# Scratch storage for the weight-norm pass of a fused attention and FFN kernel with hand-placed semaphores

A Trainium2 kernel in raw Bass, reviewed for correctness before it was run.

## The reference

~~~python
import numpy as np
import jax
import jax.numpy as jnp
def _softmax(x, axis=-1):
    return jax.nn.softmax(x, axis=axis)
def _gelu(x):
    return jax.nn.gelu(x, approximate=True)
def _silu(x):
    return jax.nn.silu(x)
def _sigmoid(x):
    return jax.nn.sigmoid(x)
def _layernorm(x, axis=-1, eps=1e-05):
    m = jnp.mean(x, axis=axis, keepdims=True)
    v = jnp.var(x, axis=axis, keepdims=True)
    return (x - m) / jnp.sqrt(v + eps)
def _scatter_add(tgt, idx, src, axis=0):
    return tgt.at[idx].add(src)
def _segment_sum(src, seg, n):
    return jax.ops.segment_sum(src, seg, n)
kernel_name = 'mk_seq_preln_d1_jaxref_r4_d8db09'
def setup_inputs(seed: int=0):
    np.random.seed(seed)
    _w = jnp.asarray
    def _L0_attn_setup():
        import jax, jax.numpy as jnp
        import numpy as np
        B, T, D_MODEL = (4, 1024, 512)
        D_LATENT = 128
        D_COMP = 64
        THETA = 10000.0
        LN_EPS = 1e-05
        def _rope_tables(seq_len: int, dim: int):
            inv_freq = 1.0 / THETA ** (jnp.arange(0, dim, 2, dtype=jnp.float32) / dim)
            freqs = jnp.arange(seq_len, dtype=jnp.float32)[:, None] * inv_freq[None, :]
            cos = jnp.concatenate([jnp.cos(freqs), jnp.cos(freqs)], axis=-1)
            sin = jnp.concatenate([jnp.sin(freqs), jnp.sin(freqs)], axis=-1)
            return (cos, sin)
        def _rotate_half(x):
            x1, x2 = jnp.split(x, 2, axis=-1)
            return jnp.concatenate([-x2, x1], axis=-1)
        key = jax.random.key(seed)
        ks = jax.random.split(key, 8)
        s = 0.02
        return {'x': jax.random.normal(ks[0], (B, T, D_MODEL), dtype=jnp.float32), 'W_to_kv': jax.random.normal(ks[1], (D_LATENT, D_MODEL), dtype=jnp.float32) * s, 'W_compress': jax.random.normal(ks[2], (D_COMP, D_LATENT), dtype=jnp.float32) * s, 'ln_gamma': jnp.ones((D_COMP,), dtype=jnp.float32), 'ln_beta': jnp.zeros((D_COMP,), dtype=jnp.float32), 'W_q_comp': jax.random.normal(ks[3], (D_COMP, D_COMP), dtype=jnp.float32) * s, 'W_kv_comp': jax.random.normal(ks[4], (2 * D_COMP, D_COMP), dtype=jnp.float32) * s, 'W_comp2lat': jax.random.normal(ks[5], (D_LATENT, D_COMP), dtype=jnp.float32) * s, 'W_out_res': jnp.zeros((D_MODEL, D_LATENT), dtype=jnp.float32), 'b_out_res': jnp.zeros((D_MODEL,), dtype=jnp.float32)}
    _L0_attn_in = _L0_attn_setup()
    def _L0_ffn_setup():
        import jax, jax.numpy as jnp
        import numpy as np
        B, S, D, H = (4, 512, 512, 2048)
        def fwht(x):
            orig_shape = x.shape
            n = orig_shape[-1]
            x = x.reshape(-1, n)
            h = 1
            while h < n:
                xb = x.reshape(-1, n // (2 * h), 2, h)
                a = xb[:, :, 0, :]
                b = xb[:, :, 1, :]
                x = jnp.stack([a + b, a - b], axis=2).reshape(-1, n)
                h *= 2
            scale = jnp.asarray(1.0 / np.sqrt(n), dtype=x.dtype)
            return (x * scale).reshape(orig_shape)
        key = jax.random.key(seed)
        kx, k1, k2, k3 = jax.random.split(key, 4)
        x = jax.random.normal(kx, (B, S, D), dtype=jnp.float32)
        W1 = jax.random.normal(k1, (H, D), dtype=jnp.float32) * (1.0 / np.sqrt(D))
        W2 = jax.random.normal(k2, (D, H), dtype=jnp.float32) * (1.0 / np.sqrt(H))
        W3 = jax.random.normal(k3, (H, D), dtype=jnp.float32) * (1.0 / np.sqrt(D))
        return {'x': x, 'W1': W1, 'W2': W2, 'W3': W3}
    _L0_ffn_in = _L0_ffn_setup()
    _d = {'L0_attn_x': _L0_attn_in['x'], 'L0_attn_W_to_kv': _L0_attn_in['W_to_kv'], 'L0_attn_W_compress': _L0_attn_in['W_compress'], 'L0_attn_ln_gamma': _L0_attn_in['ln_gamma'], 'L0_attn_ln_beta': _L0_attn_in['ln_beta'], 'L0_attn_W_q_comp': _L0_attn_in['W_q_comp'], 'L0_attn_W_kv_comp': _L0_attn_in['W_kv_comp'], 'L0_attn_W_comp2lat': _L0_attn_in['W_comp2lat'], 'L0_attn_W_out_res': _L0_attn_in['W_out_res'], 'L0_attn_b_out_res': _L0_attn_in['b_out_res'], 'L0_ffn_W1': _L0_ffn_in['W1'], 'L0_ffn_W2': _L0_ffn_in['W2'], 'L0_ffn_W3': _L0_ffn_in['W3']}
    _x0 = _d['L0_attn_x']
    _d['L0_attn_x'] = jax.random.normal(jax.random.fold_in(jax.random.key(seed), 1), (8, 1024, 512), dtype=_x0.dtype)
    del _x0
    return _d
def reference(L0_attn_x, L0_attn_W_to_kv, L0_attn_W_compress, L0_attn_ln_gamma, L0_attn_ln_beta, L0_attn_W_q_comp, L0_attn_W_kv_comp, L0_attn_W_comp2lat, L0_attn_W_out_res, L0_attn_b_out_res, L0_ffn_W1, L0_ffn_W2, L0_ffn_W3):
    def _L0_attn_ref(x, W_to_kv, W_compress, ln_gamma, ln_beta, W_q_comp, W_kv_comp, W_comp2lat, W_out_res, b_out_res):
        import jax, jax.numpy as jnp
        import numpy as np
        B, T, D_MODEL = (4, 1024, 512)
        D_LATENT = 128
        D_COMP = 64
        THETA = 10000.0
        LN_EPS = 1e-05
        def _rope_tables(seq_len: int, dim: int):
            inv_freq = 1.0 / THETA ** (jnp.arange(0, dim, 2, dtype=jnp.float32) / dim)
            freqs = jnp.arange(seq_len, dtype=jnp.float32)[:, None] * inv_freq[None, :]
            cos = jnp.concatenate([jnp.cos(freqs), jnp.cos(freqs)], axis=-1)
            sin = jnp.concatenate([jnp.sin(freqs), jnp.sin(freqs)], axis=-1)
            return (cos, sin)
        def _rotate_half(x):
            x1, x2 = jnp.split(x, 2, axis=-1)
            return jnp.concatenate([-x2, x1], axis=-1)
        Bx, Tx, _ = x.shape
        dc = W_compress.shape[0]
        kv_latent = x @ W_to_kv.T
        c = kv_latent @ W_compress.T
        mu = jnp.mean(c, axis=-1, keepdims=True)
        var = jnp.mean((c - mu) ** 2, axis=-1, keepdims=True)
        ch = (c - mu) * jax.lax.rsqrt(var + LN_EPS) * ln_gamma + ln_beta
        q = ch @ W_q_comp.T
        kv = ch @ W_kv_comp.T
        k, v = jnp.split(kv, 2, axis=-1)
        cos, sin = _rope_tables(Tx, dc)
        q = q * cos + _rotate_half(q) * sin
        k = k * cos + _rotate_half(k) * sin
        scale = 1.0 / jnp.sqrt(jnp.float32(dc))
        scores = jnp.einsum('btd,bsd->bts', q, k) * scale
        causal = jnp.tril(jnp.ones((Tx, Tx), dtype=bool))
        scores = jnp.where(causal[None], scores, jnp.float32(-1e+30))
        attn = jax.nn.softmax(scores, axis=-1)
        o = jnp.einsum('bts,bsd->btd', attn, v)
        z = o @ W_comp2lat.T
        out = z @ W_to_kv + z @ W_out_res.T + b_out_res
        return out
    def _L0_ffn_ref(x, W1, W2, W3):
        import jax, jax.numpy as jnp
        import numpy as np
        B, S, D, H = (4, 512, 512, 2048)
        def fwht(x):
            orig_shape = x.shape
            n = orig_shape[-1]
            x = x.reshape(-1, n)
            h = 1
            while h < n:
                xb = x.reshape(-1, n // (2 * h), 2, h)
                a = xb[:, :, 0, :]
                b = xb[:, :, 1, :]
                x = jnp.stack([a + b, a - b], axis=2).reshape(-1, n)
                h *= 2
            scale = jnp.asarray(1.0 / np.sqrt(n), dtype=x.dtype)
            return (x * scale).reshape(orig_shape)
        up_gate = jnp.einsum('bsd,hd->bsh', x, W1)
        up_lin = jnp.einsum('bsd,hd->bsh', x, W3)
        hidden = jax.nn.silu(up_gate) * up_lin
        hidden = fwht(hidden)
        out = jnp.einsum('bsh,dh->bsd', hidden, W2)
        return out
    x = L0_attn_x
    x = x + _L0_attn_ref(_layernorm(x, axis=-1), L0_attn_W_to_kv, L0_attn_W_compress, L0_attn_ln_gamma, L0_attn_ln_beta, L0_attn_W_q_comp, L0_attn_W_kv_comp, L0_attn_W_comp2lat, L0_attn_W_out_res, L0_attn_b_out_res)
    x = x + _L0_ffn_ref(_layernorm(x, axis=-1), L0_ffn_W1, L0_ffn_W2, L0_ffn_W3)
    return x
_drawn_inputs = setup_inputs
def setup_inputs(seed=0):
    import zlib
    import numpy as np
    out = dict(_drawn_inputs(seed))
    spreads = {'L0_attn_ln_gamma': (1.0, 0.6),
     'L0_attn_ln_beta': (0.0, 0.8),
     'L0_attn_W_out_res': (0.0, 0.8),
     'L0_attn_b_out_res': (0.0, 0.8)}
    factors = {'L0_attn_W_to_kv': 8.0,
     'L0_attn_W_compress': 8.0,
     'L0_attn_W_q_comp': 8.0,
     'L0_attn_W_kv_comp': 8.0,
     'L0_attn_W_comp2lat': 8.0}
    for name, (base, spread) in spreads.items():
        noise = np.random.default_rng([zlib.crc32(name.encode()), seed]).standard_normal(out[name].shape)
        drawn = base * np.exp(spread * noise) if base else spread * noise
        out[name] = jnp.asarray(drawn.astype(out[name].dtype))
    for name, factor in factors.items():
        out[name] = (out[name] * factor).astype(out[name].dtype)
    return out
~~~

## The kernel before

This version failed with a data race:

~~~text
RaceCondition: Single-core race (core 0)
WRITE(Ph) without proper synchronization with prior op READ(Ph) which is PE instruction #102, but this WRITE is only synchronized with PE instructions through #101.
Prior Instruction I-632 :  PE Matmult wait:S[act]>=19 out=[dt.float32@PG_set+8:[[512, 128], [1, 1]]] in=[dt.bfloat16@one1_set:[[1, 128], [1, 1]], dt.bfloat16@Ph_set:[[1024, 128], [1, 128]]] start_tensor_calc=True stop_tensor_calc=True tile_size=(128, 128) tile_position=(0, 0) 
Current Instruction I-21516 : ACT Activation wait:S[act]>=20 out=[dt.float16@Ph_set:[[1024, 128], [1, 128]]] in=[dt.float32@PB_set:[[1024, 128], [1, 128]], 0, 4096, 0] func=ActivationFunctionType.Copy  update:S[act]++1
~~~

~~~python
from contextlib import ExitStack
import numpy as np
import concourse.bass as bass
from concourse import mybir
F32 = mybir.dt.float32
F32R = mybir.dt.float32r
F16 = mybir.dt.float16
BF16 = mybir.dt.bfloat16
I32 = mybir.dt.int32
ALU = mybir.AluOpType
ACT = mybir.ActivationFunctionType
AX = mybir.AxisListType
NC = 16
NH = 16
EPS = 1e-5
WTK, WCT, WQ, WK, WV, WCL, WOR, GB, BIAS, NSM = 0, 512, 576, 640, 704, 832, 896, 1408, 1410, 1922
HAD, IDN, IDD, MSK, NCST = 0, 128, 256, 320, 576
class Program:
    ENG = ("tensor", "vector", "scalar", "gpsimd", "sync")
    def __init__(self, nc, ctx):
        self.nc, self.ctx = nc, ctx
        self.queue = {e: [] for e in self.ENG}
        self.sems, self.count = {}, {}
    def sem(self, name):
        if name not in self.sems:
            self.sems[name] = self.ctx.enter_context(self.nc.semaphore(name))
            self.count[name] = 0
        return self.sems[name]
    def put(self, eng, fn, waits, sem, by=1):
        self.sem(sem)
        self.count[sem] += by
        self.queue[eng].append((fn, [w for w in waits if w is not None], sem, by))
        return sem, self.count[sem]
    def play(self, eng_name, eng):
        seen = {}
        for fn, waits, sem, by in self.queue[eng_name]:
            for s, v in waits:
                if seen.get(s, 0) < v:
                    eng.wait_ge(self.sems[s], v)
                    seen[s] = v
            fn(eng).then_inc(self.sems[sem], by)
def build_kernel(nc, x, xT, w13, w2, small, cst, tab, out):
    with ExitStack() as ctx:
        P = Program(nc, ctx)
        def sb(name, shape, dt):
            return ctx.enter_context(nc.sbuf_tensor(name, shape, dt))
        WA = sb("WA", [128, NH * 2048], F16)
        W2 = sb("W2s", [128, NH, 2, 512], F16)
        ring = sb("ring", [128, 8, 512], F32)
        xnT = [sb(f"xnT{i}", [128, 2, 4, 512], F16) for i in range(2)]
        sil = sb("sil", [128, 512], F32)
        hd = sb("hd", [128, 512], F32)
        hT = sb("hT", [128, 2, 2, 512], F16)
        cosT = sb("cosT", [128, 1024], F32)
        sinT = sb("sinT", [128, 1024], F32)
        Q = sb("Q", [128, 512], F32R)
        Kh = sb("Kh", [128, 1024], F32R)
        Kl = sb("Kl", [128, 1024], F32R)
        V = sb("V", [128, 8, 128], F16)
        xraw = sb("xraw", [128, 2, 512], F32)
        xh = sb("xh", [128, 512], F32R)
        xl = sb("xl", [128, 512], F32R)
        VT = sb("VT", [128, 512], F32R)
        xs = sb("xs", [128, 512], F32)
        xnp = sb("xnp", [128, 2, 512], F16)
        PB = sb("PB", [128, 1024], F32)
        Ph = sb("Ph", [128, 1024], F16)
        Pl = sb("Pl", [128, 1024], F16)
        PT = sb("PT", [128, 2, 1024], F16)
        oh = sb("oh", [128, 128], F32R)
        ol = sb("ol", [128, 128], F32R)
        Mh = sb("Mh", [128, 512], F32R)
        Ml = sb("Ml", [128, 512], F32R)
        bb = sb("bb", [128, 512], F32)
        Wc = sb("Wc", [128, 4, 128], F32R)
        Wph = sb("Wph", [128, 4, 128], F32R)
        Wpl = sb("Wpl", [128, 4, 128], F32R)
        cs = sb("cst_s", [128, NCST], F32)
        id16 = sb("id16", [128, 128], F16)
        idbf = sb("idbf", [128, 128], BF16)
        one1 = sb("one1", [128, 1], BF16)
        srow = sb("srow", [128, 2, 2048], BF16)
        st = sb("st", [128, 160], F32)
        sti = sb("sti", [128, 160], I32)
        afs = sb("afs", [128, 80], F32)
        pbias = sb("pbias", [128, 4], F32)
        sbf = sb("sbf", [128, 32], BF16)
        xTc = xs
        wsm = xnT[1][:, :, :, :].rearrange("p a b c -> p (a b c)").bitcast(F32)
        Fw = WA[:, :].bitcast(F32)
        F0, F1 = Fw[:, 0:8192], Fw[:, 8192:16384]
        XY = ctx.enter_context(nc.psum_tensor("XY", [128, 1024], F32))
        PG = ctx.enter_context(nc.psum_tensor("PG", [128, 512], F32))
        PU = ctx.enter_context(nc.psum_tensor("PU", [128, 512], F32))
        PD = ctx.enter_context(nc.psum_tensor("PD", [128, 4, 512], F32))
        X, Y = XY[:, 0:512], XY[:, 512:1024]
        X16, Y16 = X.bitcast(F16), Y.bitcast(F16)
        had, idn = cs[:, HAD:HAD + 128], cs[:, IDN:IDN + 128]
        idd, msk = cs[:, IDD:IDD + 64], cs[:, MSK:MSK + 256]
        gam, bet = wsm[:, GB:GB + 1], wsm[:, GB + 1:GB + 2]
        def mm(parts, waits, sem="pe"):
            def go(e):
                for o, l, r, a, z in parts:
                    last = e.matmul(o, l, r, start=a, stop=z)
                return last
            return P.put("tensor", go, waits, sem)
        def tr(parts, ident, waits, sem="pe"):
            def go(e):
                for o, i in parts:
                    last = e.transpose(o, i, ident)
                return last
            return P.put("tensor", go, waits, sem)
        def act(o, i, func, waits, sem="act", **kw):
            return P.put("scalar", lambda e: e.activation(o, i, func, **kw), waits, sem)
        def tt(o, a, b, op, waits, sem="dve", eng="vector"):
            return P.put(eng, lambda e: e.tensor_tensor(o, a, b, op), waits, sem)
        def ts(o, a, s1, s2, op0, op1, waits, sem="dve"):
            if op1 is None:
                return P.put("vector", lambda e: e.tensor_scalar(o, a, s1, None, op0), waits, sem)
            return P.put("vector", lambda e: e.tensor_scalar(o, a, s1, s2, op0, op1), waits, sem)
        def stt(o, a, s, b, op0, op1, waits, sem="dve"):
            return P.put("vector", lambda e: e.scalar_tensor_tensor(o, a, s, b, op0, op1), waits, sem)
        def red(o, i, op, waits, sem="dve", **kw):
            return P.put("vector", lambda e: e.tensor_reduce(o, i, AX.X, op, **kw), waits, sem)
        def dma(o, i, waits, sem):
            return P.put("sync", lambda e: e.dma_start(o, i), waits, sem, 16)
        def rsqrt(v, y, t, ti, waits):
            k = ts(ti, v.bitcast(I32), 1, None, ALU.logical_shift_right, None, waits)
            k = ts(y.bitcast(I32), ti, -1.0, 1597463007.0, ALU.mult, ALU.add, [k])
            for _ in range(4):
                k = tt(t, y, y, ALU.mult, [k])
                k = tt(t, t, v, ALU.mult, [k])
                k = ts(t, t, -0.5, 1.5, ALU.mult, ALU.add, [k])
                k = tt(y, y, t, ALU.mult, [k])
            return k
        T = {}
        k_sm = dma(wsm[:, 0:NSM], small, [], "d_small")
        k_cst = dma(cs[:, :], cst, [], "d_cst")
        k_tab = [dma(t[:, :], tab[i], [], f"d_tab{i}") for i, t in enumerate((cosT, sinT))]
        def load_x(n):
            for t in range(4):
                r = (n % 2) * 4 + t
                w = [T["store", n - 2, t]] if n >= 2 else ([T["wp", NH - 1]] if n == 1 else [])
                T["x", n, t] = dma(ring[:, r, :], x[(n * 4 + t) * 128:(n * 4 + t + 1) * 128, :], w, f"d_x{r}")
        def load_xT(n, k):
            w = [T["xl", n, k - 2]] if k >= 2 else ([T["xl", n - 1, k + 2]] if n else [])
            T["xT", n, k] = dma(xraw[:, k % 2, :], xT[n, :, k, :], w, f"d_xT{k % 2}")
        load_xT(0, 0)
        load_xT(0, 1)
        load_x(0)
        for q in range(4):
            T["w2", q] = dma(F0[:, q * 2048:(q + 1) * 2048], w2[:, q * 2048:(q + 1) * 2048], [], f"d_w2{q}")
        k_i16 = act(id16[:, :], idn, ACT.Copy, [k_cst])
        k_ibf = act(idbf[:, :], idn, ACT.Copy, [k_cst])
        k_one = P.put("gpsimd", lambda e: e.memset(one1[:, :], 1.0), [], "pool")
        def small_weights():
            m1, m2 = st[:, 0:1], st[:, 1:2]
            k1 = red(m1, wsm[:, WTK:WTK + 512], ALU.add, [k_sm])
            k1 = ts(m1, m1, 1.0 / 512, None, ALU.mult, None, [k1])
            kt = ts(PB[:, 0:512], wsm[:, WTK:WTK + 512], m1, None, ALU.subtract, None, [k1])
            k2 = red(m2, wsm[:, WCT:WCT + 64], ALU.add, [k_sm])
            k2 = ts(m2, m2, 1.0 / 64, None, ALU.mult, None, [k2])
            kc = ts(PB[:, 512:576], wsm[:, WCT:WCT + 64], m2, None, ALU.subtract, None, [k2])
            km = mm([(X[:, k * 64:(k + 1) * 64], PB[:, k * 128:(k + 1) * 128], PB[:, 512:576], True, True)
                     for k in range(4)], [kt, kc])
            xv = X[:, 0:256].rearrange("p (k c) -> p k c", k=4)
            kh = P.put("vector", lambda e: e.tensor_copy(Wc[:, :, 0:64], xv), [km], "dve")
            T["Wc"] = tt(Wc[:, :, 64:128], xv, Wc[:, :, 0:64].bitcast(F32), ALU.subtract, [kh])
            wf = PB[:, 0:512].rearrange("p (i c) -> p i c", i=4)
            ks = [km]
            for i, base in ((0, WQ), (2, WK)):
                for h in range(2):
                    src = wsm[:, base:base + 64]
                    ks.append(ts(wf[:, i, h * 64:h * 64 + 64], src, 1.0, None, ALU.mult, None, [k_sm, km]))
                    ks.append(ts(wf[:, i + 1, h * 64:h * 64 + 32], src[:, 32:64], -1.0, None, ALU.mult, None, [km]))
                    ks.append(ts(wf[:, i + 1, h * 64 + 32:h * 64 + 64], src[:, 0:32], 1.0, None, ALU.mult, None, [km]))
            kb = mm([(Y[:, i:i + 1], wf[0:64, i, :], bet[0:64, :], True, True) for i in range(4)], [ks[-1]])
            T["pbias"] = P.put("vector", lambda e: e.tensor_copy(pbias[:, :], Y[:, 0:4]), [kb], "dve")
            wg = xs[:, :].rearrange("p (i c) -> p i c", i=4)
            kg = ts(wg, wf, gam, None, ALU.mult, None, [ks[-1]])
            kh = P.put("vector", lambda e: e.tensor_copy(Wph[:, :, :], wg), [kg], "dve")
            T["Wp"] = tt(Wpl[:, :, :], wg, Wph[:, :, :].bitcast(F32), ALU.subtract, [kh])
            ka = tt(PB[:, 512:1024], wsm[:, WTK:WTK + 512], wsm[:, WOR:WOR + 512], ALU.add, [k_sm, km])
            k1 = mm([(Y[0:64, :], wsm[:, WCL:WCL + 64], PB[:, 512:1024], True, True)], [ka, T["pbias"]])
            k1 = P.put("vector", lambda e: e.tensor_copy(PB[0:64, 0:512], Y[0:64, :]), [k1, T["Wp"], kb], "dve")
            k1 = mm([(X, wsm[0:64, WV:WV + 128], PB[0:64, 0:512], True, True)], [k1, T["Wc"]])
            kM = P.put("vector", lambda e: e.tensor_copy(PB[:, 512:1024], X), [k1], "dve")
            kb = mm([(Y, bet[0:64, :].broadcast_to([64, 128]), PB[0:64, 512:1024], True, True)], [kM, k1])
            T["bb"] = tt(bb[:, :], Y, wsm[:, BIAS:BIAS + 512], ALU.add, [kb])
            kg = ts(PB[:, 0:512], PB[:, 512:1024], gam, None, ALU.mult, None, [kM])
            kh = P.put("vector", lambda e: e.tensor_copy(Mh[:, :], PB[:, 0:512]), [kg], "dve")
            T["M"] = tt(Ml[:, :], PB[:, 0:512], Mh[:, :].bitcast(F32), ALU.subtract, [kh])
        def attention(n):
            c, first = n % 2, n == 0
            pos = c * 512
            steps = []
            def stats():
                load_x(n)
            def xstats():
                for t in range(4):
                    r = (n % 2) * 4 + t
                    k = P.put("vector", lambda e, t=t, r=r: e.bn_stats(st[:, 8 + 6 * t:14 + 6 * t], ring[:, r, :]),
                              [T["x", n, t]], "dve")
                    T["xs1", n, t] = k
                for t in range(4):
                    r = (n % 2) * 4 + t
                    k = P.put("vector", lambda e, t=t: e.bn_aggr(st[:, 32 + 2 * t:34 + 2 * t], st[:, 8 + 6 * t:14 + 6 * t]),
                              [T["xs1", n, t]], "dve")
                    T["xb", n, t] = tt(ring[:, r, :], ring[:, r, :], bb[:, :], ALU.add,
                                       [T["xs1", n, t], T["bb"]], "pool", "gpsimd")
                T["xst", n] = k
            def conv(k):
                def go():
                    w = [T["xT", n, k], T["cp", n, k - 1] if k else T.get(("cp", n - 1, 3))]
                    T["xh", n, k] = act(xh[:, :], xraw[:, k % 2, :], ACT.Copy, w)
                    T["xl", n, k] = tt(xl[:, :], xraw[:, k % 2, :], xh[:, :].bitcast(F32), ALU.subtract,
                                       [T["xh", n, k], w[1]])
                    if k < 2:
                        load_xT(n, k + 2)
                return go
            def cproj(k):
                def go():
                    T["cp", n, k] = mm([(X, Wc[:, k, :], xh[:, :], k == 0, False),
                                        (X, Wc[:, k, :], xl[:, :], False, k == 3)],
                                       [T["xl", n, k], T["Wc"], T.get("Xfree")])
                return go
            def latent():
                T["cT"] = act(xTc[:, :], X, ACT.Copy, [T["cp", n, 3], T.get("xsfree"), T.get("Wp")])
                T["Xfree"] = T["cT"]
            def latent2():
                T["ct"] = mm([(Y[:, t * 64:t * 64 + 64], xTc[:, t * 128:(t + 1) * 128], idd, True, True)
                              for t in range(4)], [T["cT"], T.get("Yfree"), k_cst])
            def norm1():
                c0, c1 = PB[:, 0:256], PB[:, 256:512]
                c3 = c0.rearrange("p (t c) -> p t c", t=4)
                k0 = P.put("vector", lambda e: e.tensor_copy(c0, Y[:, 0:256]), [T["ct"], T.get("PBfree"), T.get("M")], "dve")
                T["Yfree"] = k0
                k = tt(c1, c0, c0, ALU.mult, [k0])
                k = red(st[:, 40:44], c1.rearrange("p (t c) -> p t c", t=4), ALU.add, [k])
                var = st[:, 32:40].rearrange("p (t c) -> p t c", t=4)[:, :, 1]
                k2 = ts(st[:, 44:48], var, EPS, EPS * EPS, ALU.mult, ALU.add, [T["xst", n]])
                k = stt(st[:, 48:52], st[:, 40:44], 1.0 / 64, st[:, 44:48], ALU.mult, ALU.add, [k, k2])
                k = rsqrt(st[:, 48:52], st[:, 52:56], st[:, 56:60], sti[:, 0:4], [k])
                k = ts(st[:, 52:56], st[:, 52:56], 256.0, None, ALU.mult, None, [k])
                cn = c1.rearrange("p (t c) -> p t c", t=4)
                k = tt(cn, c3, st[:, 52:56].unsqueeze(2).broadcast_to([128, 4, 64]), ALU.mult, [k])
                vh, vl = V[:, 4 * c:4 * c + 4, 0:64], V[:, 4 * c:4 * c + 4, 64:128]
                k = P.put("vector", lambda e: e.tensor_copy(vh, cn), [k, T.get("PVlast")], "dve")
                T["V", n] = tt(vl, cn, vh, ALU.subtract, [k])
            def vT():
                k = tr([(X16[:, t * 128:(t + 1) * 128], V[:, 4 * c + t, :]) for t in range(4)], id16[:, :],
                       [T["V", n], T["Xfree"], k_i16])
                T["VT"] = act(VT[:, :], X16[:, 0:512], ACT.Copy, [k, T.get("VTfree")], scale=1.0 / 256)
                T["Xfree"] = T["VT"]
            def proj(i):
                def go():
                    T["pj", i] = mm([(X, Wph[:, i, :], VT[:, :], True, False), (X, Wpl[:, i, :], VT[:, :], False, True),
                                     (Y, Wph[:, i + 1, :], VT[:, :], True, False), (Y, Wpl[:, i + 1, :], VT[:, :], False, True)],
                                    [T["VT"], T["Xfree"], T["Yfree"], T["Wp"]])
                    T["VTfree"] = T["pj", i]
                    a, b = PB[:, 0:512], PB[:, 512:1024]
                    ka = stt(a, X, pbias[:, i:i + 1], cosT[:, pos:pos + 512], ALU.add, ALU.mult,
                             [T["pj", i], T["V", n], T.get("rope"), T["pbias"], k_tab[0]])
                    T["Xfree"] = ka
                    kb = stt(b, Y, pbias[:, i + 1:i + 2], sinT[:, pos:pos + 512], ALU.add, ALU.mult,
                             [T["pj", i], T.get("rope"), T.get("PBfree"), k_tab[1]])
                    T["Yfree"] = kb
                    k = tt(a, a, b, ALU.add, [ka, kb])
                    if i == 0:
                        kq = act(Q[:, :], a, ACT.Copy, [k, T.get("Qfree")])
                        T["Q"] = tt(Q[64:128, :], a[64:128, :], Q[64:128, :].bitcast(F32), ALU.subtract, [kq])
                    else:
                        kk = act(Kh[:, pos:pos + 512], a, ACT.Copy, [k, T.get("Qfree")])
                        T["K"] = tt(Kl[:, pos:pos + 512], a, Kh[:, pos:pos + 512].bitcast(F32), ALU.subtract, [kk])
                    T["rope"] = T["Q"] if i == 0 else T["K"]
                return go
            def tile(ti):
                t, ns = ti % 4, ti + 1
                W = max(256, ns * 128)
                r = (n % 2) * 4 + t
                q = Q[:, t * 128:(t + 1) * 128]
                c_ = 64 + 8 * (ti % 2)
                nmax, rsum, rinv = st[:, c_:c_ + 1], st[:, c_ + 1:c_ + 2], st[:, c_ + 2:c_ + 3]
                def scores():
                    parts = []
                    for a in range(0, W, 512):
                        z = min(W, a + 512)
                        if z - a < 256:
                            z = a + 256
                        parts += [(XY[:, a:z], q, Kh[:, a:z], True, False), (XY[:, a:z], q, Kl[:, a:z], False, True)]
                    w = [T["Q"], T["K"], T["Xfree"]] + ([T["Yfree"]] if W > 512 else [])
                    k = mm(parts, w)
                    T["Qfree"] = k
                    d = (ns - 1) * 128
                    k = tt(XY[:, d:d + 128], XY[:, d:d + 128], msk[:, 0:128], ALU.add, [k])
                    k = red(rsum, XY[:, 0:ns * 128], ALU.max, [k, T.get(("rinv", ti % 2))])
                    T["nmax"] = ts(nmax, rsum, -0.125, None, ALU.mult, None, [k, T.get(("exp", ti % 2))])
                def exps():
                    w = ns * 128
                    k = P.put("scalar", lambda e: e.activation(PB[:, 0:w], XY[:, 0:w], ACT.Exp, bias=nmax, scale=0.125,
                                                               accum_out=rsum), [T["nmax"], T.get("Pl"), T["rope"]], "act")
                    T["exp", ti % 2] = k
                    T["Xfree"] = k
                    if w > 512:
                        T["Yfree"] = k
                    T["Ph"] = act(Ph[:, 0:w], PB[:, 0:w], ACT.Copy, [k, T.get("Tlast")], scale=4096.0)
                def low():
                    w = ns * 128
                    T["Pl"] = stt(Pl[:, 0:w], PB[:, 0:w], 4096.0, Ph[:, 0:w], ALU.mult, ALU.subtract, [T["Ph"], T.get("Tlast")])
                    T["PBfree"] = T["Pl"]
                    k = ts(rinv, rsum, float(2 ** 20), None, ALU.mult, None, [T["exp", ti % 2], T.get(("x2", ti % 2))])
                    T["rinv", ti % 2] = P.put("vector", lambda e: e.reciprocal(rinv, rinv), [k], "dve")
                def trans(g):
                    s0, s1 = 4 * g, min(ns, 4 * g + 4)
                    m = s1 - s0
                    k = tr([(Y16[:, (h * m + s) * 128:(h * m + s + 1) * 128], (Ph, Pl)[h][:, (s0 + s) * 128:(s0 + s + 1) * 128])
                            for h in range(2) for s in range(m)], id16[:, :], [T["Pl"], T["Yfree"]])
                    T["Tlast"] = k
                    k = act(PT[:, g, 0:2 * m * 128], Y16[:, 0:2 * m * 128], ACT.Copy, [k, T.get(("PVg", g))])
                    T["Yfree"] = T["PT", g] = k
                def pv(g):
                    s0, s1 = 4 * g, min(ns, 4 * g + 4)
                    m = s1 - s0
                    parts = [(X[:, 0:128], V[:, s0 + s, :], PT[:, g, (h * m + s) * 128:(h * m + s + 1) * 128],
                              s0 + s == 0 and h == 0, s0 + s == ns - 1 and h == 1)
                             for s in range(m) for h in range(2)]
                    k = mm(parts, [T["PT", g], T["Xfree"]])
                    T["PVg", g] = T["PVlast"] = k
                    if s1 == ns:
                        k = P.put("vector", lambda e: e.tensor_copy(oh[:, :], X[:, 0:128]), [k, T.get("opm")], "dve")
                        T["o"] = T["Xfree"] = tt(ol[:, :], X[:, 0:128], oh[:, :].bitcast(F32), ALU.subtract, [k])
                def outp():
                    T["opm"] = k = mm([(Y, oh[:, :], Mh[:, :], True, False), (Y, oh[:, :], Ml[:, :], False, False),
                                       (Y, ol[:, :], Mh[:, :], False, True)], [T["o"], T["Yfree"], T["M"]])
                    xt = ring[:, r, :]
                    k = stt(xt, Y, rinv, xt, ALU.mult, ALU.add, [k, T["rinv", ti % 2], T["xb", n, t]])
                    T["x2", ti % 2] = T["Yfree"] = k
                    k = P.put("vector", lambda e: e.bn_stats(st[:, 80:86], xt), [k], "dve")
                    k = P.put("vector", lambda e: e.bn_aggr(st[:, 86:88], st[:, 80:86]), [k], "dve")
                    k = ts(st[:, 88:89], st[:, 87:88], EPS, None, ALU.add, None, [k])
                    k = rsqrt(st[:, 88:89], st[:, 89:90], st[:, 90:91], sti[:, 8:9], [k])
                    k = ts(st[:, 89:90], st[:, 89:90], 1024.0, None, ALU.mult, None, [k])
                    k = ts(xs[:, :], xt, st[:, 86:87], st[:, 89:90], ALU.subtract, ALU.mult, [k, T.get("xh16"), T["ct"]])
                    T["xh16"] = act(xnp[:, 0, :], xs[:, :], ACT.Copy, [k, T.get("XT")])
                    T["xn16"] = tt(xnp[:, 1, :], xs[:, :], xnp[:, 0, :], ALU.subtract, [T["xh16"], T.get("XT")])
                    T["xsfree"] = T["xn16"]
                def xtr():
                    T["XT"] = k = tr([(X16[:, (h * 4 + j) * 128:(h * 4 + j + 1) * 128], xnp[:, h, j * 128:(j + 1) * 128])
                                      for h in range(2) for j in range(4)], id16[:, :], [T["xn16"], T["Xfree"]])
                    k = act(xnT[n % 2][:, :, :, t * 128:(t + 1) * 128], X16.rearrange("p (h j c) -> p h j c", h=2, j=4),
                            ACT.Copy, [k, T.get(("Uend", n - 2))] + ([T["bb"], T["M"], T["pbias"]] if n == 1 else []))
                    T["Xfree"] = T["xn", n, t] = k
                out_ = [scores, exps, low, lambda: trans(0)]
                if ns > 4:
                    out_ += [lambda: (pv(0), trans(1)), lambda: pv(1)]
                else:
                    out_ += [lambda: pv(0)]
                return out_ + [outp, xtr]
            if n:
                steps.append(lambda: (stats(), load_xT(n, 0), load_xT(n, 1)))
            steps.append(xstats)
            steps.append(conv(0))
            for k in range(4):
                steps.append(lambda k=k: (cproj(k)(), conv(k + 1)() if k < 3 else None))
            steps += [latent, latent2, norm1, vT, proj(0), proj(2)]
            for ti in range(4 * c, 4 * c + 4):
                steps += tile(ti)
            return steps
        def butterfly(s, q):
            h = 1 << s
            src, dst = (F0, F1) if s % 2 == 0 else (F1, F0)
            a = src.rearrange("p (g two h n) -> p g two h n", two=2, h=h, n=512)
            b = dst.rearrange("p (g two h n) -> p g two h n", two=2, h=h, n=512)
            pairs = [(g, i) for g in range(8 // h) for i in range(h)]
            w = [T["w2", i] for i in range(4)] if s == 0 else [T["bf", s - 1]]
            for g, i in pairs[2 * q:2 * q + 2]:
                u, v = a[:, g, 0, i, :], a[:, g, 1, i, :]
                tt(b[:, g, 0, i, :], u, v, ALU.add, w)
                k = tt(b[:, g, 1, i, :], u, v, ALU.subtract, w)
            if q == 3:
                T["bf", s] = k
        def norms(h):
            b = h % 2
            raw = ring[:, 4 + 2 * b:6 + 2 * b, :].rearrange("p a c -> p (a c)")
            k = dma(raw, w13[:, h, :], [T.get(("sq", h - 2))], f"d_w{b}")
            sq = (Ph, Pl)[b][:, :].bitcast(BF16)
            T["sq", h] = k = act(sq, raw, ACT.Square, [k, T.get(("nm", h - 2)), T.get("Tlast")])
            T["nm", h] = mm([(PG[:, i * 16 + h:i * 16 + h + 1], sq[:, i * 128:(i + 1) * 128], one1[:, :], True, True)
                             for i in range(8)], [k, k_one])
        def scales():
            n2, e, s = st[:, 96:128], sti[:, 16:48], sti[:, 48:80]
            v = PG[:, 0:128].rearrange("p (w k h) -> p w h k", w=2, k=4)
            k = red(n2.rearrange("p (w h) -> p w h", w=2), v, ALU.add, [T["nm", NH - 1]])
            T["PGfree"] = k
            k = ts(n2, n2, 1e-30, 1e30, ALU.max, ALU.min, [k])
            k = ts(e, n2.bitcast(I32), 23, None, ALU.logical_shift_right, None, [k])
            k = ts(e, e, 1.0, None, ALU.add, None, [k])
            ke = ts(e, e, 1, None, ALU.logical_shift_right, None, [k])
            def power(dst, src, mul, add, waits):
                k = ts(s[:, 0:src.shape[1]], src, mul, add, ALU.mult, ALU.add, waits)
                return ts(dst.bitcast(I32), s[:, 0:src.shape[1]], 23, None, ALU.logical_shift_left, None, [k])
            s1 = st[:, 128:160]
            k = power(s1, e, -1.0, 204.0, [ke])
            kb = P.put("vector", lambda e_: e_.tensor_copy(sbf[:, :], s1), [k], "dve")
            k = power(afs[:, 0:16], e[:, 0:16], 1.0, 40.0, [kb])
            k = power(afs[:, 16:32], e[:, 0:16], -1.0, 172.0, [k])
            k = tt(e[:, 0:16], e[:, 0:16], e[:, 16:32], ALU.add, [k])
            k = power(afs[:, 32:48], e[:, 0:16], 1.0, -5.0, [k])
            T["sc"] = ts(afs[:, 32:48], afs[:, 32:48], float(np.float32(1.0 / np.sqrt(2048))), None, ALU.mult, None, [k])
            for w in range(2):
                for j in range(4):
                    k = mm([(PD[:, j, i * 128:(i + 1) * 128], sbf[:, w * 16 + j * 4 + i:w * 16 + j * 4 + i + 1].broadcast_to([128, 128]),
                             idbf[:, :], True, True) for i in range(4)], [kb, T.get("srow"), k_ibf])
                k = act(srow[:, w, :], PD[:, :, :].rearrange("p a b -> p (a b)"), ACT.Copy, [k])
                T["srow"] = k
        def fwht(j):
            b = (PG, PU)[j % 2]
            k = mm([(b[:, :], had, F0[:, j * 512:(j + 1) * 512], True, True)], [T["bf", 3], T.get(("fe", j - 2)), T["PGfree"]])
            T["fm", j] = k
            T["fe", j] = k = act(F1[:, j * 512:(j + 1) * 512], b[:, :], ACT.Copy, [k, T["sc"]], scale=afs[:, 32 + j:33 + j])
            T["mx", j] = red(afs[:, 48 + j:49 + j], F1[:, j * 512:(j + 1) * 512], ALU.max, [k], apply_absolute_value=True)
        def scale2():
            g, gi = st[:, 4:5], sti[:, 12:13]
            k = red(g, afs[:, 48:64], ALU.max, [T["mx", NH - 1]])
            k = P.put("gpsimd", lambda e: e.partition_all_reduce(st[:, 5:6], g, 128, bass.bass_isa.ReduceOp.max), [k], "pool")
            k = ts(st[:, 5:6], st[:, 5:6], 1e-30, None, ALU.max, None, [k])
            k = ts(gi, st[:, 5:6].bitcast(I32), 23, None, ALU.logical_shift_right, None, [k])
            k = ts(sti[:, 13:14], gi, -1.0, 268.0, ALU.mult, ALU.add, [k])
            k = ts(afs[:, 64:65].bitcast(I32), sti[:, 13:14], 23, None, ALU.logical_shift_left, None, [k])
            k = ts(sti[:, 14:15], gi, 1.0, -14.0, ALU.mult, ALU.add, [k])
            T["s2"] = ts(afs[:, 65:66].bitcast(I32), sti[:, 14:15], 23, None, ALU.logical_shift_left, None, [k])
        def split2(j):
            f = F1[:, j * 512:(j + 1) * 512]
            k = act(W2[:, j, 0, :], f, ACT.Copy, [T["s2"]], scale=afs[:, 64:65])
            T["W2", j] = stt(W2[:, j, 1, :], f, afs[:, 64:65], W2[:, j, 0, :], ALU.mult, ALU.subtract, [k])
        def wprep(h):
            b = h % 2
            raw = ring[:, 4 + 2 * b:6 + 2 * b, :].rearrange("p a c -> p (a c)")
            free = T["fm", NH - 1] if h < 8 else T["W2", NH - 1]
            k = dma(raw, w13[:, h, :], [T["wp", h - 2] if h >= 2 else T["sq", NH - 1]], f"d_w{b}")
            for w in range(2):
                rv = raw[:, w * 512:(w + 1) * 512].rearrange("p (k c) -> p k c", k=4)
                sv = srow[:, w, h * 128:(h + 1) * 128].unsqueeze(1).broadcast_to([128, 4, 128])
                k1 = tt(rv, rv, sv, ALU.mult, [k, T["srow"]])
                d = WA[:, h * 2048 + w * 1024:h * 2048 + (w + 1) * 1024]
                k2 = act(d[:, 0:512], raw[:, w * 512:(w + 1) * 512], ACT.Copy, [k1, free])
                T["wp", h] = tt(d[:, 512:1024], raw[:, w * 512:(w + 1) * 512], d[:, 0:512], ALU.subtract, [k2, free])
        def product(bank, n, h, w, waits, sem):
            base = h * 2048 + w * 1024
            parts = []
            for k in range(4):
                wh = WA[:, base + k * 128:base + (k + 1) * 128]
                wl = WA[:, base + 512 + k * 128:base + 512 + (k + 1) * 128]
                xa, xb_ = xnT[n % 2][:, 0, k, :], xnT[n % 2][:, 1, k, :]
                parts += [(bank[:, :], wh, xa, k == 0, False), (bank[:, :], wh, xb_, False, False),
                          (bank[:, :], wl, xa, False, k == 3)]
            return mm(parts, waits, sem)
        def gate(n, h):
            w = [T["xn", n, t] for t in range(4)] + ([T["wp", h]] if n == 0 else [])
            T["G"] = product(PG, n, h, 0, w + [T.get("silu"), T["fe", NH - 2]], "g")
            T["silu"] = act(sil[:, :], PG[:, :], ACT.Silu, [T["G"], T.get("hd")], "silu", scale=afs[:, h:h + 1])
        def up(n, h):
            b = h % 2
            T["U"] = product(PU, n, h, 1, [T.get("hd"), T["fe", NH - 1]], "u")
            if h == NH - 1:
                T["Uend", n] = T["U"]
            T["hd"] = stt(hd[:, :], PU[:, :], afs[:, 16 + h:17 + h], sil[:, :], ALU.mult, ALU.mult,
                          [T["U"], T["silu"], T.get("hi")], "hd")
            T["hi"] = act(hT[:, b, 0, :], hd[:, :], ACT.Copy, [T["hd"], T.get(("D", b))], "hi")
            T["lo", b] = tt(hT[:, b, 1, :], hd[:, :], hT[:, b, 0, :], ALU.subtract, [T["hi"], T.get(("D", b))], "lo")
        def down(n, h):
            b = h % 2
            parts = []
            for t in range(4):
                a, z = hT[:, b, 0, t * 128:(t + 1) * 128], hT[:, b, 1, t * 128:(t + 1) * 128]
                parts += [(PD[:, t, :], a, W2[:, h, 0, :], h == 0, False), (PD[:, t, :], a, W2[:, h, 1, :], False, False),
                          (PD[:, t, :], z, W2[:, h, 0, :], False, h == NH - 1)]
            w = [T["lo", b], T["srow"]] + ([T["W2", h]] if n == 0 else []) + ([T["ev", n - 1]] if n and h == 0 else [])
            T["D", b] = mm(parts, w, "d")
        def finish(n):
            for t in range(4):
                r = (n % 2) * 4 + t
                T["ev", n] = stt(ring[:, r, :], PD[:, t, :], afs[:, 65:66], ring[:, r, :], ALU.mult, ALU.add,
                                 [T["D", (NH - 1) % 2]], "ev")
                T["store", n, t] = dma(out[(n * 4 + t) * 128:(n * 4 + t + 1) * 128, :], ring[:, r, :], [T["ev", n]], f"d_o{r}")
        small_weights()
        prep = [lambda s=s, q=q: butterfly(s, q) for s in range(4) for q in range(4)]
        prep += []
        side = [lambda h=h: norms(h) for h in range(NH)] + [scales]
        a0 = attention(0)
        main = list(a0)
        lead = []
        for i in range(max(len(prep), len(side))):
            if i < len(side):
                lead.append(side[i])
            if i < len(prep):
                lead.append(prep[i])
        lead += [lambda j=j: fwht(j) for j in range(NH)] + [scale2]
        lead += [lambda j=j: split2(j) for j in range(4)] + [lambda h=h: wprep(h) for h in range(2)]
        done = 0
        for i, f in enumerate(main):
            f()
            upto = (i + 1) * len(lead) // len(main)
            while done < upto:
                lead[done]()
                done += 1
        for n in range(NC):
            todo = []
            if n == 0:
                late = [lambda j=j: split2(j) for j in range(4, NH)]
                for h in range(2, NH):
                    todo.append(lambda h=h: [g() for g in (late[2 * (h - 2):2 * (h - 1)] + [lambda: wprep(h)])])
            if n + 1 < NC:
                todo += attention(n + 1)
            slot, used = 0, 0
            def fill():
                nonlocal slot, used
                slot += 1
                skip = 2 if n else 0
                upto = -(-(slot - skip) * len(todo) // (3 * NH - 1 - skip))
                while used < min(upto, len(todo)):
                    todo[used]()
                    used += 1
            for h in range(NH):
                gate(n, h)
                fill()
                up(n, h)
                fill()
                if h:
                    down(n, h - 1)
                elif n:
                    down(n - 1, NH - 1)
                    finish(n - 1)
                if h < NH - 1:
                    fill()
            while used < len(todo):
                todo[used]()
                used += 1
        down(NC - 1, NH - 1)
        finish(NC - 1)
        ends = [T["store", n, t] for n in (NC - 2, NC - 1) for t in range(4)]
        block = ctx.enter_context(nc.Block())
        @block.sync
        def _(eng):
            P.play("sync", eng)
            for s, v in ends:
                eng.wait_ge(P.sems[s], v)
        @block.tensor
        def _(eng):
            P.play("tensor", eng)
        @block.vector
        def _(eng):
            P.play("vector", eng)
        @block.scalar
        def _(eng):
            P.play("scalar", eng)
        @block.gpsimd
        def _(eng):
            P.play("gpsimd", eng)
def constants():
    i = np.arange(128)
    bits = np.array([bin(v).count("1") for v in range(128)])
    had = np.where(bits[i[:, None] & i[None, :]] % 2, -1.0, 1.0)
    two = np.concatenate([np.eye(64), np.eye(64)], 0)
    mask = np.where(np.arange(256)[None, :] <= i[:, None], 0.0, -1e30)
    cst = np.concatenate([had, np.eye(128), two, mask], 1).astype(np.float32)
    inv = np.float32(1) / (10000.0 ** (np.arange(0, 64, 2) / 64)).astype(np.float32)
    ang = (np.arange(1024, dtype=np.float32)[:, None] * inv[None, :]).T.astype(np.float64)
    ang = np.concatenate([ang] * 4, 0)
    return cst, np.stack([np.cos(ang), np.sin(ang)]).astype(np.float32)
def kernel(L0_attn_x, L0_attn_W_to_kv, L0_attn_W_compress, L0_attn_ln_gamma, L0_attn_ln_beta, L0_attn_W_q_comp,
           L0_attn_W_kv_comp, L0_attn_W_comp2lat, L0_attn_W_out_res, L0_attn_b_out_res, L0_ffn_W1, L0_ffn_W2, L0_ffn_W3):
    import concourse.bacc as bacc
    from concourse.bass_utils import run_bass_kernel_spmd
    a = np.asarray
    x = a(L0_attn_x).reshape(NC * 512, 512)
    xT = x.reshape(NC, 512, 4, 128).transpose(0, 3, 2, 1)
    w13 = np.stack([a(w).reshape(NH, 128, 4, 128).transpose(3, 0, 2, 1) for w in (L0_ffn_W1, L0_ffn_W3)], 2)
    w13 = w13.reshape(128, NH, 1024)
    w2 = a(L0_ffn_W2).T.reshape(NH, 128, 512).transpose(1, 0, 2).reshape(128, NH * 512)
    twice = lambda m: np.concatenate([m, m], 0)
    kv = a(L0_attn_W_kv_comp)
    wv = kv[64:128]
    col = lambda v: twice(a(v)[:, None])
    small = np.concatenate([
        a(L0_attn_W_to_kv), a(L0_attn_W_compress).T, twice(a(L0_attn_W_q_comp).T), twice(kv[0:64].T),
        twice(np.concatenate([wv, wv], 1)), a(L0_attn_W_comp2lat), a(L0_attn_W_out_res).T,
        col(L0_attn_ln_gamma), col(L0_attn_ln_beta), np.broadcast_to(a(L0_attn_b_out_res)[None, :], (128, 512))], 1)
    cst, tab = constants()
    arrays = {"x": x, "xT": xT, "w13": w13, "w2": w2, "small": small, "cst": cst, "tab": tab}
    arrays = {k: np.ascontiguousarray(v) for k, v in arrays.items()}
    nc = bacc.Bacc("TRN2", target_bir_lowering=False, num_devices=1)
    aps = {k: nc.dram_tensor(k, v.shape, mybir.dt.from_np(v.dtype), kind="ExternalInput").ap() for k, v in arrays.items()}
    out = nc.dram_tensor("out", (NC * 512, 512), F32, kind="ExternalOutput").ap()
    build_kernel(nc, out=out, **aps)
    r = run_bass_kernel_spmd(nc, [arrays], core_ids=[0])
    return r.results[0]["out"].reshape(8, 1024, 512)
~~~

## The change

The kernel computes row norms of W1 and W3 as preparation work interleaved with the first attention chunk. It squares each weight block on ScalarE into a bf16 scratch and sums it over partitions with a ones matmul into `PG`. The change moves that scratch from the softmax buffers `Ph` and `Pl` to the FFN's hidden-activation buffer `hT`. `hT` is idle until the first `up`, so the norm pass and the softmax tiles no longer share storage and the `Tlast` wait can be dropped.

~~~diff
--- before.py
+++ after.py
@@ -382,10 +382,10 @@
         def norms(h):
             b = h % 2
             raw = ring[:, 4 + 2 * b:6 + 2 * b, :].rearrange("p a c -> p (a c)")
             k = dma(raw, w13[:, h, :], [T.get(("sq", h - 2))], f"d_w{b}")
-            sq = (Ph, Pl)[b][:, :].bitcast(BF16)
-            T["sq", h] = k = act(sq, raw, ACT.Square, [k, T.get(("nm", h - 2)), T.get("Tlast")])
+            sq = hT[:, b, :, :].rearrange("p a c -> p (a c)").bitcast(BF16)
+            T["sq", h] = k = act(sq, raw, ACT.Square, [k, T.get(("nm", h - 2))])
             T["nm", h] = mm([(PG[:, i * 16 + h:i * 16 + h + 1], sq[:, i * 128:(i + 1) * 128], one1[:, :], True, True)
                              for i in range(8)], [k, k_one])
         def scales():
             n2, e, s = st[:, 96:128], sti[:, 16:48], sti[:, 48:80]
~~~

## The check

The check is the build for the chip, then a run in the instruction-level simulator with its race detector on. The run must end, and the outputs must be finite and agree with the reference within bounds. The ways it can end:

A. it passes
B. a data race: two accesses to the same memory (SBUF, PSUM or DRAM) that nothing orders, a PSUM bank conflict among them
C. a semaphore race: a wait that different increments can meet, or an increment or clear that is not ordered with a wait and can change what the wait sees
D. deadlock or hang: instructions wait on each other for ever, whether the build finds the cycle, the simulator stops, or the run times out
E. NaN or inf turns up in an output or on the way
F. wrong values: finite, but they differ from the reference by more than the check allows
G. a read of memory that was never written or still holds another tile's data, or an access out of bounds
H. the build refuses the kernel: no space, an operand or instruction that the hardware rules do not allow, or a check of the builder such as low-precision accumulation
I. the chip stops the program with an error

## The review, before the run

**The reported race.** Tile 0's `Ph` write waited only for the exponential and `Tlast`, while a later `norms` matmul still read `Ph`. After the change `norms` touches neither `Ph` nor `Pl`. Their remaining PE readers are the transposes, and both writers wait on `Tlast`.

**`hT` as scratch, most at risk.**
- Within `norms`, the square into half `b` waits on `nm(h-2)`, the last PE reader of that half. The matmuls wait on the square.
- The hand-over to the FFN has no named wait: `T.get(("D", b))` is None for h = 0 and 1.
- The order exists anyway. `hi` waits on `hd`, `hd` waits on `T["U"]`, and U is a PE instruction issued after all sixteen `nm` groups. The reported message counts PE synchronisation "through #101", so a later PE completion covers earlier ones.
- `lo` waits on `hi`, which covers the ScalarE squares as well as the PE reads.
- Steady state: `D[b]` at `up(n,h)` is `down(n,h-2)`. Across chunks it is `down(n-1,14)`, then `down(n-1,15)`. Both are already queued.

**Shape and dtype.** `hT[:, b, :, :]` is [128, 2, 512] fp16 and contiguous, so it merges to 1024 elements. A bf16 bitcast keeps the element size. `raw` is also [128, 1024].

**Ring slots 4 to 7.** `norms` DMA h waits on `sq(h-2)`. `wprep(0)` and `wprep(1)` wait on `sq 15`, and later ones on `wp(h-2)`, which follows the ScalarE read. `load_x(1)` waits on `wp 15`. Later loads wait on the store of chunk n-2.

**PSUM banks.**
- `PG`: norm columns i*16+h fill 0..127 exactly. `scales` waits on `nm 15`, `fwht` on `PGfree`, and `gate` on `fe 14` and `silu`.
- `PU`: `up` waits on `fe 15` and `hd`.
- `PD`: `down` waits on `srow`, and at h = 0 on the previous chunk's last `ev`.
- X and Y: every PE writer in `attention` takes `Xfree` or `Yfree`. For ns > 4, `exps` sets both. `trans(1)` waits for the ScalarE read of `trans(0)`, and no other group opens in X between `pv(0)` and `pv(1)`.

**WA overlay.** Four butterfly stages end in F0. `wprep` for h < 8 overwrites F0 after `fm 15`. For h >= 8 it overwrites F1 after `W2 15`. The late splits 4..15 are queued with wprep 2..7, before wprep 8.

**wsm over `xnT[1]`.** Chunk 1's first write waits on `bb`, `M` and `pbias`, which cover the VectorE and PE readers. Later writes wait on `Uend(n-2)`.

**Deadlock and counts.** Every wait names an earlier `put`, and each engine plays its queue in that order, so the graph has no cycle. Each compute semaphore has one engine. DMA semaphores are per slot, and reuse is serialised by data waits. Before `gate(0,h)` about 3.77h fill items have run, against the h-1 needed. For n >= 1 the skip of 2 puts `finish(n-1)` ahead of the next chunk's `load_x`.

**Small buffers.** `xs`/`xTc` is guarded by `ct`, `xsfree` and `xh16`. `xnp` is guarded by `XT`, `V` by `PVlast`, `Kh`/`Kl`/`Q` by `Qfree`, and `PB` by `Pl`, `PBfree` and `rope`.

**Numerics.**
- Probabilities carry 4096, V carries 256, and `rinv` removes 2^20.
- The FFN row scales cancel: `hd` carries 2^(132-e1-e3) and W2 carries 2^(e1+e3-132).
- For unit row norms, scaled weights and hidden values stay well inside fp16. The W2 maximum is brought below 2^15.
- The squares are still bf16 and only choose power-of-two scales, so the move does not alter values.

**Least trust.** The implicit PE-order hand-over of `hT` deserves the least trust. After it come the parts the earlier run probably never reached: `scales`, `partition_all_reduce`, Silu and the whole steady-state FFN. No broken edge was found there.

A 0.79, B 0.08, C 0.01, D 0.01, E 0.02, F 0.05, G 0.01, H 0.02, I 0.01

Forecast: A

## The result

The version failed with a data race.

~~~text
RaceCondition: Single-core race (core 0)
WRITE(hd) without proper synchronization with prior op READ(hd) which is DVE instruction #604, but this WRITE is only synchronized with DVE instructions through #603.
Prior Instruction I-14881 : DVE TensorTensor wait:S[d]>=14 out=[dt.float16@hT_set+1536:[[2048, 128], [1, 512]]] in=[dt.float32@hd_set:[[512, 128], [1, 512]], dt.float16@hT_set+1024:[[2048, 128], [1, 512]]] op=AluOpType.subtract  update:S[lo]++1
Current Instruction I-14884 : DVE TensorScalarPtr wait:S[silu]>=17 out=[dt.float32@hd_set:[[512, 128], [1, 512]]] in=[dt.float32@PU_set:[[512, 128], [1, 512]], dt.float32@afs_set+16:[[80, 128], [1, 1]], dt.float32@sil_set:[[512, 128], [1, 512]]] op0=AluOpType.mult reverse0=False op1=AluOpType.mult reverse1=False apply_transpose=False is_tensor_scalar_addr=False is_scalar_tensor_tensor=True is_tensor_tensor_scan=False negate_second_output=False  update:S[hd]++1
~~~

## The repair

A later version passed the same check. Against the failing version:

~~~diff
--- before.py
+++ after.py
@@ -465,7 +465,7 @@
             if h == NH - 1:
                 T["Uend", n] = T["U"]
             T["hd"] = stt(hd[:, :], PU[:, :], afs[:, 16 + h:17 + h], sil[:, :], ALU.mult, ALU.mult,
-                          [T["U"], T["silu"], T.get("hi")], "hd")
+                          [T["U"], T["silu"], T.get("hi"), T.get(("lo", 1 - b))], "hd")
             T["hi"] = act(hT[:, b, 0, :], hd[:, :], ACT.Copy, [T["hd"], T.get(("D", b))], "hi")
             T["lo", b] = tt(hT[:, b, 1, :], hd[:, :], hT[:, b, 0, :], ALU.subtract, [T["hi"], T.get(("D", b))], "lo")
         def down(n, h):
~~~

## Why

The race is on `hd`, the fp32 hidden buffer that every FFN block reuses. `up` puts three accesses to it:

- The VectorE `stt` writes it under `[T["U"], T["silu"], T.get("hi")]`.
- The ScalarE `hi` copy reads it.
- The VectorE `T["lo", b] = tt(...)` also reads it, to form the low half.

The next write must wait for both readers, but its list names only `hi`. No wait in `up` or `gate` orders it after `lo`. Both are VectorE instructions, and the checker does not take queue order on one engine as completion.

**Which trips.** The prior instruction writes `hT` at offset 1536, the low half of b = 1, and waits `S[d]>=14`. With sixteen blocks per chunk, the 14th `d` is `down(0,13)`, so this is `lo` of `up(0,15)`. The current instruction waits `S[silu]>=17`, so it is the `hd` write of `up(1,0)`.

**What the write had waited for.**
- `hi`: the 16th `hi` waits on `hd(0,15)`, the VectorE instruction put just before `lo`. That matches "through #603" against #604. `lo` has already waited for that `hi`, so `play` drops the repeated wait through `seen`.
- `U`: the product waits on `hd(0,15)`. `down(0,15)`, the PE group that waits on this `lo`, is put after `up(1,0)`, so PE had not yet waited for it.
- `silu`: it waits on `G` and `hd`. `G` waits on `xn` copies whose VectorE input comes from `outp`, put before `up(0,15)`.

**Why not on an earlier trip.** Filler work covered the missing edge. Between `up(0,0)` and `up(0,1)`, fill items 3 to 6 run, all of them splits and `wprep`. In `wprep` a VectorE multiply feeds a ScalarE copy, and a second VectorE op waits on that copy. VectorE thereby waits for one of its own instructions later than `lo`. No report came before the 17th `silu`, so the other trips of chunk 0 had some such cover.

At the boundary there is none. Chunk 0 has 14 + 45 = 59 fill items over 47 slots:
- Slot 45 ends at item 57.
- Slot 46, before `up(0,15)`, runs item 58, the last `outp`.
- Slot 47 runs item 59, the last `xtr`, which uses only PE and ScalarE.

In chunk 1, `skip` is 2 and 41 items are queued, so slot 1 gives `upto` = 0. Nothing reaches VectorE between `lo(0,15)` and `hd(1,0)`.

**The change under review did not create this.** It touches only `norms`. The lines of `up` are the same in the earlier version, which stopped sooner on `Ph`. This run got past that point, and the passing version keeps the squares in `hT`, so the move did remove the first race.

**The repair** adds `T.get(("lo", 1 - b))` to the `hd` write. Blocks alternate b and `NH` is even, so `("lo", 1 - b)` is always the immediately preceding `lo`, across the chunk boundary too. At `up(0,0)` it is None. VectorE now waits for the `lo` semaphore, which rises when the reader completes. That cures the hazard on every trip and no longer depends on where filler falls. The diff has no other lines.

What the evidence does not settle is whether any other `hd` pair would have been reported after this one, since the run stopped here.

## On a chip

Nothing shown settles whether a chip would give wrong values. The Trainium skill's VectorE page ("VectorE: DVE Perf Modes") measures stale data for an unsynchronised read-after-write between consecutive VectorE instructions, and says a next instruction that is not held can start before the pipeline empties. This fault is a write after a read, which that page does not measure, so the code relies on an order that is not shown to be guaranteed.

## The review in hindsight

The forecast of A was wrong. The review named "the whole steady-state FFN" as little trusted and then wrote "No broken edge was found there."

The step that failed is the buffer inventory. "Small buffers" lists `xs`, `xnp`, `V`, `Kh`/`Kl`/`Q` and `PB`, and leaves out `hd`. In the `hT` section `hd` appears only as a link in the chain, "`hi` waits on `hd`, `hd` waits on `T["U"]`", and never as storage that is overwritten sixteen times a chunk. The line "`lo` waits on `hi`" was used to protect `hT`, without asking who waits for `lo` before the next `hd`.

Listing the readers of `hd` would have shown it: `hi` and `lo` read it, and of these two the writer's list names only `hi`, as `T.get("hi")`. Much of the rest of the code passes VectorE keys to VectorE successors, as in `rsqrt`, which signals that order between two VectorE instructions here needs a wait.

The review also noted "the skip of 2" for chunks n >= 1 but used it only for `load_x`. Taken with the last two slots of chunk 0, that skip shows that `up(1,0)` follows `up(0,15)` with no VectorE work between them.

Its closing of the `Ph` race and of the `hT` hand-over agrees with the runs.

## What to carry to other kernels

For each reused buffer, list every reader and check that the next writer waits for each one, readers on the writer's own engine included; in this check, program order on one engine did not count as completion. Where filler work is interleaved, an edge may exist only because filler supplies it, so examine the seams between outer trips, where the filler runs out. When a change removes the reported race, review the code that the stopped run never reached as if it were new.
